# A graph attention layer followed by a gated state-space feed-forward block

A Trainium2 kernel in raw Bass, and a series of changes to it. Each change is traced through the code, then its result is given.

The 4096 nodes form NT = 32 row tiles, handled as NG = 8 groups of IT = 4 tiles and BLOCKS = 16 blocks per group. Sync loads adjacency blocks into four `adj_in` slots, the scalar engine turns them into edges with `sign`, the tensor engine turns them, and the vector engine writes int8 edge codes into one of two `code` buffers. The scalar engine (`maskA`) and the vector engine (`maskC`) make masks from the codes for the tensor engine's products, and each group's codes are spilled to `code_dram`. A second round loads those codes back through four slots of `code0` and carries each row tile through the state-space block. Each engine runs its own program, and counted semaphores such as `coded`, `spilled`, `signed` and `mm_done` order them.

## The inputs

The reference program's inputs, by name, type and shape:

~~~text
x: float32 [4096, 128]
adj: float32 [4096, 4096]
L0_gnn_h0: float32 [4096, 128]
L0_gnn_a: float32 [256, 1]
L0_gnn_temp: float32 [5]
L0_ffn_W_in: float32 [128, 644]
L0_ffn_conv_w: float32 [384, 4]
L0_ffn_conv_b: float32 [384]
L0_ffn_dt_bias: float32 [4]
L0_ffn_A_log: float32 [4]
L0_ffn_D: float32 [4]
L0_ffn_norm_w: float32 [256]
L0_ffn_W_out: float32 [256, 128]
L0_ffn_W_lin: float32 [128, 128]
L0_ffn_b_lin: float32 [128]
~~~

## The kernel

This version passes the check below. Parts that the changes do not touch are left out, as marked.

~~~python
from contextlib import ExitStack
import numpy as np
import concourse.bass as bass
from concourse import mybir
F32 = mybir.dt.float32
F32R = mybir.dt.float32r
BF16 = mybir.dt.bfloat16
I8 = mybir.dt.int8
ALU = mybir.AluOpType
ACT = mybir.ActivationFunctionType
AX_X = mybir.AxisListType.X
P = 128
SHIFT = 30.0
THRESH = 1e-06
EPS = 1e-05
HUGE = 1e30
FREE = 2.0
LINK = 127.0
SLOPE = 0.2
def gnn_ffn_kernel(nc, x, adj, h0, a, temp, W_in, conv_w, conv_b, dt_bias, A_log, D, norm_w, W_out, W_lin, b_lin, out):
    N, F = x.shape
    NT = N // P
    IT = 4
    NG = NT // IT
    JB = 8
    NB = NT // JB
    BLOCKS = IT * NB
    JH = NT // BLOCKS
    XC = F + 2
    MASKS = 4
    TRB = 4
    EDGE_SLOTS = 8
# ... lines 33 to 38 left out
    f1_dram = nc.dram_tensor("f1_tiles", (NT, P), F32, kind="Internal").ap()
    code_dram = nc.dram_tensor("edge_codes", (NT, P, NT * P), I8, kind="Internal").ap()
    with ExitStack() as ctx:
        def sb(name, shape, dt=F32):
            return ctx.enter_context(nc.sbuf_tensor(name, shape, dt))
        def sem(name):
            return ctx.enter_context(nc.semaphore(name))
        def psum(name, shape, dt=F32):
            return ctx.enter_context(nc.psum_tensor(name, shape, dt))
        def shared(name, shape, dt, then):
            with nc.sbuf_tensor(name, shape, dt) as first:
# ... lines 50 to 58 left out
        ROOM_R = 2 * 4 * P + 2 * P
# ... lines 60 to 99 left out
        def y_buffer(side):
            return ywork[:, side * JB * F:(side + 1) * JB * F].rearrange("p (t c) -> p t c", c=F)
# ... lines 102 to 107 left out
            def __init__(self, flat):
                self.flat, self.at = flat, 0
# ... lines 110 to 124 left out
        DI = W_out.shape[0]
        NH = dt_bias.shape[0]
        HD = DI // NH
        DS = (conv_w.shape[0] - DI) // 2
        TAPS = conv_w.shape[1]
        CB = conv_w.shape[0] // P
        KB = DI // P
# ... lines 132 to 192 left out
        S = {n: sem(n) for n in names}
        block = ctx.enter_context(nc.Block())
        R1 = NG * BLOCKS
        LEAD = 2
        SLOTS = 4
        STAGES = 5
        def wait(eng, name, value):
            if not isinstance(value, int) or value > 0:
                eng.wait_ge(S[name], value)
        def code_count(n, k, b):
            return (n - b - k * NB) + 16 if not isinstance(n, int) else (n - b - k * NB) // NB // SLOTS * 16 + 16
        def schedule(eng, slot):
            def fixed(s_):
                slot(s_, s_ % SLOTS, s_ < NT, s_ + 1 < NT, [0 <= s_ - d < NT for d in range(1, STAGES + 1)])
# ... lines 207 to 213 left out
        LAST = NT - 1
# ... lines 215 to 218 left out
        def in_banks(c):
            return (accA[0], accC[0]) if isinstance(c, int) and c >= NT - 2 else (ps[2], ps[3])
# ... lines 221 to 224 left out
        def mix_of(c):
            return wmix_last if isinstance(c, int) and c == LAST else wmix
        def x_turned(c):
            return accC[1][:, 3 * P:4 * P] if isinstance(c, int) and c == LAST else ps[0][:, 0:P]
# ... lines 229 to 232 left out
        def g_place(c):
            return accA[1][:, 0:P] if isinstance(c, int) and c >= NT - 3 else ps[1][:, 0:P]
# ... lines 235 to 238 left out
        XCH = 4
        TPC = NT // XCH
        def series(z):
            root = np.sqrt(z)
            return np.where(z > 1e-8, 2 * np.arctanh(root) / np.maximum(root, 1e-9), 2 + 2 * z / 3)
        top = 1.0 / 9.0
        points = top / 2 * (1 - np.cos(np.pi * (np.arange(64) + 0.5) / 64))
        log_c = [float(c) for c in np.polynomial.Polynomial.fit(points, series(points), 5, domain=[0, top]).convert().coef]
        def f1_bank(c):
            return accC[0] if c % 2 else accC[1]
        SPILL_AT = 2
        F1_AT = 13
        FIRST = [(0, 0), (0, 1), (0, 2), (1, 0), (1, 1), (0, 3), (1, 2), (1, 3)]
        Y2_AT = [[0, 1], [2, 3], [], [4, 5], [6, 7], [8, 9], [], [10, 11], [12, 13], [14, 15], [], [16, 17], [18, 19], [20, 21], [22], [23], [24, 25, 26, 27]]
        @block.sync
        def _(sp):
            def load_x(k):
                sp.dma_start(xn[:, k * TPC:(k + 1) * TPC, :], x_v[:, k * TPC:(k + 1) * TPC, :]).then_inc(S[f"x_in{k}"], 16)
            load_x(0)
            load_x(1)
            sp.dma_start(a2_row, a[F:2 * F].rearrange("f o -> o f").broadcast_to([P, F])).then_inc(S["small_in"], 16)
            sp.dma_start(a_col[:], a[0:F]).then_inc(S["small_in"], 16)
            load_x(2)
            load_x(3)
            def load_adj(G, h, wait=True):
                row = sp.snap(G) if not isinstance(G, int) else G
                if wait:
                    sp.wait_ge(S["signed"], G * BLOCKS + (h - 3))
                src = adj_v[bass.ds(row, 1), :, :, h * JH * P:(h + 1) * JH * P].rearrange("g p i j -> (g p) i j")
                sp.dma_start(adj_in[:, h % 4], src).then_inc(S[f"adj_in{h % 4}"], 16)
            for h in range(4):
                load_adj(0, h, wait=False)
            sp.dma_start(grow[:, 0:5], temp.rearrange("(o c) -> o c", o=1).broadcast_to([P, 5])).then_inc(S["temp_in"], 16)
            for h in range(4, BLOCKS):
                if h == F1_AT:
                    sp.wait_ge(S["f1_copied"], 8)
                    sp.dma_start(f1_dram.rearrange("(o t) i -> o (t i)", o=1), f1_rows[0:1, :]).then_inc(S["f1_out"], 16)
                if h == F1_AT + 1:
                    sp.wait_ge(S["f1_out"], 16)
                    sp.dma_start(f1_tiles, f1_dram).then_inc(S["f1_laid"], 16)
                load_adj(0, h)
            for h in range(BLOCKS):
                load_adj(1, h)
            with nc.sync.Fori(1, NG // 2) as u:
                for par in range(2):
                    for h in range(BLOCKS):
                        load_adj(u * 2 + par, h)
            def load_codes(T, k):
                row = sp.snap(T) if not isinstance(T, int) else T
                if not isinstance(T, int) or T >= SLOTS:
                    taken = sp.snap((T - SLOTS + 1) * NB + R1) if not isinstance(T, int) else (T - SLOTS + 1) * NB + R1 + (2 if T == SLOTS else 0)
                    sp.wait_ge(S["maskA_ready"], taken)
                    sp.wait_ge(S["maskC_ready"], taken)
                sp.dma_start(code0[:, k, :], code_dram[bass.ds(row, 1)].rearrange("i p j -> (i p) j")).then_inc(S[f"codes_in{k}"], 16)
            sp.wait_ge(S["spilled"], 16 * (NG - 1))
            sp.wait_ge(S["maskA_ready"], R1 - BLOCKS)
            sp.wait_ge(S["maskC_ready"], R1 - BLOCKS)
            for T in range(SLOTS - 1):
                load_codes(T, T)
            sp.wait_ge(S["mm_done"], R1 - NB + 1)
            zw = DI + CB * P
            sp.dma_start(w_zdt[:, 0:DI], W_in[:, 0:DI]).then_inc(S["w_in"], 16)
            sp.dma_start(w_zdt[:, DI:DI + NH], W_in[:, zw:zw + NH]).then_inc(S["w_in"], 16)
            sp.dma_start(w_xbc, W_in[:, DI:zw]).then_inc(S["w_in"], 16)
            sp.dma_start(w_out, W_out.rearrange("(k p) n -> p k n", p=P)).then_inc(S["w_in"], 16)
            sp.dma_start(w_lin, W_lin).then_inc(S["w_in"], 16)
            sp.dma_start(conv_wt, conv_w.rearrange("(k p) n -> p k n", p=P)).then_inc(S["w_in"], 16)
            sp.dma_start(conv_bt, conv_b.rearrange("(k p) -> p k", p=P), allow_slow_non_contiguous=True).then_inc(S["w_in"], 16)
            sp.dma_start(normw, norm_w.rearrange("(k p) -> p k", p=P), allow_slow_non_contiguous=True).then_inc(S["w_in"], 16)
            for dst, src, n in ((b_row, b_lin, P), (dt_b, dt_bias, NH), (a_row, A_log, NH)):
                sp.dma_start(dst, src.rearrange("(o c) -> o c", o=1).broadcast_to([P, n])).then_inc(S["w_in"], 16)
            heads_of = D.rearrange("(k h) -> h k", h=P // HD)
            for h in range(P // HD):
                sp.dma_start(d_col[h * HD:(h + 1) * HD], heads_of[h:h + 1].broadcast_to([HD, KB]),
                             allow_slow_non_contiguous=True).then_inc(S["w_in"], 16)
            def load_rows(T, k):
                row = sp.snap(T) if not isinstance(T, int) else T
                wait(sp, "base_done", T - 1)
                sp.dma_start(x_in[:, k], xt_v[bass.ds(row, 1)].rearrange("i p j -> (i p) j")).then_inc(S[f"rowx_in{k}"], 16)
                sp.dma_start(h0_in[:, k], h0_v[bass.ds(row, 1)].rearrange("i p j -> (i p) j")).then_inc(S[f"rowx_in{k}"], 16)
            def store(T, k):
                row = sp.snap(T) if not isinstance(T, int) else T
                sp.wait_ge(S["out_done"], T + 1)
                sp.dma_start(out_v[bass.ds(row, 1)].rearrange("i p j -> (i p) j"), outb[:, k]).then_inc(S[f"stored{k}"], 16)
            sp.wait_ge(S["spilled"], 16 * NG)
            sp.wait_ge(S["mm_done"], R1)
            load_rows(0, 0)
            def slot(s_, k, now, then, ok):
                if not isinstance(s_, int) or s_ + SLOTS - 1 < NT:
                    load_codes(s_ + (SLOTS - 1), (k + SLOTS - 1) % SLOTS)
                if then:
                    load_rows(s_ + 1, (k + 1) % 2)
                if ok[4]:
                    store(s_ - 5, (k - 1) % 2)
# ... lines 333 to 338 left out
        def _(pool):
            g = nc.gpsimd
            chain = [0]
            def link(ins):
                chain[0] += 1
                ins.then_inc(S["pch"], 1)
                pool.wait_ge(S["pch"], chain[0])
            def step_to(ins):
                chain[0] += 1
                ins.then_inc(S["pch"], 1)
            def end_chain():
                g.sem_clear(S["pch"])
                chain[0] = 0
# ... lines 352 to 363 left out
            for k in range(XCH):
# ... lines 365 to 367 left out
                if k < XCH - 1:
                    g.tensor_scalar(shift_mean[:, mine], mv[:, mine, 0], -1.0, None, ALU.mult)
                    link(g.tensor_tensor(rstd[:, mine], rstd[:, mine], consts[:, 0, mine], ALU.pow))
                    g.tensor_tensor(shift_mean[:, mine], shift_mean[:, mine], rstd[:, mine], ALU.mult).then_inc(S["rstd_done"], 1)
                else:
                    g.tensor_tensor(rstd[:, mine], rstd[:, mine], consts[:, 0, mine], ALU.pow).then_inc(S["rstd_done"], 1)
            end_chain()
            def y_product(q, side, prod):
# ... lines 376 to 426 left out
            def feature_sum(T):
                row = g.snap(T) if not isinstance(T, int) else T
                link(g.tensor_tensor(featsum[:], featsum[:], xn[:, bass.ds(row, 2), :], ALU.add))
# ... lines 430 to 440 left out
                def over_rows(i, j):
                    return coef[:, i:j].broadcast_to([P, t1 - t0])
# ... lines 443 to 473 left out
            def heads(ap, width):
                return ap.rearrange("p (h w) -> p h w", h=NH)
            def second_rstd(c):
# ... lines 477 to 479 left out
                link(g.tensor_tensor(tiny[:, 1, 1:2], tiny[:, 1, 0:1], consts[:, 0, 0:1], ALU.pow))
                g.tensor_scalar(tiny[:, 1, 2:3], tiny[:, 0, 0:1], tiny[:, 1, 1:2], -1.0, ALU.mult, ALU.mult).then_inc(S["rstd2"], 1)
            def split_dam(c, kc):
                wait(pool, "dt_ready", c + 1)
# ... lines 484 to 492 left out
                m.then_inc(S["dam_ready"], 1)
            def norm_scale(c):
                wait(pool, "ssq_ready", c + 1)
                wait(pool, "out_done", c)
                link(g.tensor_tensor(tiny[:, 6, 0:1], tiny[:, 6, 1:2], consts[:, 3, 0:1], ALU.add))
                g.tensor_tensor(tiny[:, 6, 2:3], tiny[:, 6, 0:1], consts[:, 0, 0:1], ALU.pow).then_inc(S["rs_ready"], 1)
            def decayed_state(c, kc):
                wait(pool, "exp_done", c + 1)
                wait(pool, "st_done", c)
                g.tensor_tensor(heads(pstate[0:DS], HD), heads(state[0:DS, kc], HD),
                                tiny[0:DS, 4 + kc, NH:2 * NH].unsqueeze(2).broadcast_to([DS, NH, HD]), ALU.mult).then_inc(S["ps_ready"], 1)
            def x1_with_bias(c, kt):
                wait(pool, "out_done", c - 3)
                g.tensor_tensor(x1b[:, kt], x1[:, kt % 2], b_row, ALU.add).then_inc(S["x1b_done"], 1)
            def slot(s_, k, now, then, ok):
                if ok[0]:
                    second_rstd(s_ - 1)
                if now:
                    base_of(s_, k)
                if isinstance(s_, int) and s_ == 1:
                    pool.wait_ge(S["last_feat"], 1)
                    base_scalars(NT - 2, NT)
                if ok[1]:
                    split_dam(s_ - 2, k % 2)
                if ok[3]:
                    norm_scale(s_ - 4)
                if isinstance(s_, int) and s_ == LAST:
                    return
                if ok[2]:
                    decayed_state(s_ - 3, (k - 3) % 2)
                if ok[0]:
                    x1_with_bias(s_ - 1, (k - 1) % SLOTS)
                end_chain()
# ... lines 526 to 543 left out
        def _(dve):
            v = nc.vector
            def statistics(k):
                dve.wait_ge(S[f"x_in{k}"], 16)
                for t in range(k * TPC, (k + 1) * TPC):
                    v.bn_stats(stats[:, t, :], xn[:, t, :]).then_inc(S["vch"], 1)
                for t in range(k * TPC, (k + 1) * TPC):
                    dve.wait_ge(S["vch"], t + 1)
                    last = v.bn_aggr(mv[:, t, :], stats[:, t, :])
                last.then_inc(S["stats_done"], 1)
            def normalise(k):
                dve.wait_ge(S["rstd_done"], k + 1)
                for t in range(k * TPC, (k + 1) * TPC):
                    v.tensor_scalar(xn[:, t, :], xn[:, t, :], mv[:, t, 0:1], rstd[:, t:t + 1], ALU.subtract, ALU.mult).then_inc(S["norm_late"], 1)
            def dots(k):
                for t in range(k * TPC, (k + 1) * TPC):
# ... lines 560 to 577 left out
            def biases():
                dve.wait_ge(S["spread_done"], 1)
                v.tensor_reduce(grow[:, 6:7], ps[3][:, 0:P], AX_X, ALU.max).then_inc(S["shift_done"], 1)
                dve.wait_ge(S["shift_done"], 1)
                dve.wait_ge(S["fmax_done"], 1)
# ... lines 583 to 586 left out
            def y_low_a(q):
                dve.wait_ge(S["yA_hi"], q + 1)
                v.tensor_tensor(Y[:, q * JB:(q + 1) * JB, 0, 1, 0:F], y_first(q, 0),
                                Y[:, q * JB:(q + 1) * JB, 0, 0, 0:F].bitcast(F32), ALU.subtract).then_inc(S["yA_done"], 1)
            def y2_low(t):
                for side in range(2):
                    dve.wait_ge(S["y2_hi"], 2 * t + side + 1)
                    y = y2_of(t, side)
                    v.scalar_tensor_tensor(out=y[:, 1], in0=xn[:, t, :], scalar=colw[:, side, t, 0:1], in1=y[:, 0].bitcast(F32),
                                           op0=ALU.mult, op1=ALU.subtract).then_inc(S["y2_done"], 1)
            def turned(jt):
                words = ps[jt // JH % TRB][:, :].bitcast(I8)
                return words.rearrange("p (i r y) -> p i r y", i=IT, y=4)[:, :, :, 2 + jt % JH]
            def codes(G, par, jt):
                n = G * NT + jt
                dve.wait_ge(S["tr_done"], n + 1)
                rows = bass.ds(v.snap(G * 512) if not isinstance(G, int) else G * 512, 512)
                v.scalar_tensor_tensor(
                    out=code[par][:, :, jt * P:(jt + 1) * P], in0=f1_rows[:, rows].rearrange("p (i r) -> p i r", i=IT),
                    scalar=neg_f2[:, jt:jt + 1], in1=turned(jt),
                    op0=ALU.is_le, op1=ALU.subtract).then_inc(S["coded"], 1)
            def mask_c(n, src, b):
                wait(dve, "mm_done", n - (MASKS - 1))
                v.tensor_scalar(maskC[:, b % MASKS], src, 1.0 - LINK, None, ALU.is_equal).then_inc(S["maskC_ready"], 1)
            def mask1(G, par, b):
                if b >= BLOCKS:
                    G, par, b = G + 1, 1 - par, b - BLOCKS
                it, ch = b // NB, b % NB
                dve.wait_ge(S["coded"], G * NT + (NT if it else (ch + 1) * JB))
                mask_c(G * BLOCKS + b, code[par][:, it, ch * JB * P:(ch + 1) * JB * P], b)
            def sum1(T, k):
                row = v.snap(T) if not isinstance(T, int) else T
                w = roww[:, bass.ds(row, 1), 1:2].rearrange("p a b -> p (a b)")
                dve.wait_ge(S["acc_read"], T + 1)
                wait(dve, "scaled_done", T - 1)
                both = accC[k][:, 0:2 * XC].rearrange("p (a b) -> p a b", a=2)
                v.scalar_tensor_tensor(out=ps_sum[:, k], in0=both, scalar=w, in1=acc_s[:, k], op0=ALU.mult, op1=ALU.add).then_inc(S["summed"], 1)
            def feat1(T, k):
                row = v.snap(T) if not isinstance(T, int) else T
                mine = xn[:, bass.ds(row, 1), :].rearrange("p a b -> p (a b)")
                wait(dve, "feat_done", T)
                dve.wait_ge(S["scaled_done"], T + 1)
                inside = chain[0] > 0
                link(v.scalar_tensor_tensor(out=fwork[:, 0], in0=mine, scalar=k_one[:, k], in1=scaled[:, k], op0=ALU.mult, op1=ALU.add))
                link(v.tensor_scalar(fwork[:, 1], fwork[:, 0], -THRESH, THRESH, ALU.max, ALU.min))
                v.tensor_tensor(mine, fwork[:, 0], fwork[:, 1], ALU.subtract).then_inc(S["feat_done"], 1)
                if inside:
                    dve.wait_ge(S["feat_done"], T + 1)
                else:
                    end_chain()
            def supertile(G, par, first=False, last=False):
                for b in range(BLOCKS):
                    it, ch = b // NB, b % NB
                    if not (last and b + LEAD >= BLOCKS):
                        mask1(G, par, b + LEAD)
                    if not last:
                        if b == 0:
                            wait(dve, "maskA_ready", G * BLOCKS)
                            wait(dve, "spilled", G * 16)
                        if first and b == 0:
                            dve.wait_ge(S["f1_copied"], 8)
                            dve.wait_ge(S["yC_done"], NB)
                            dve.wait_ge(S["yA_done"], NB)
                        for j in range(JH):
                            codes(G + 1, 1 - par, b * JH + j)
                    if ch == 2 and not (first and it < 1):
                        sum1(G * IT + (it - 1), (it - 1) % 2)
                    if ch == 2 and not (first and it < 2):
                        feat1(G * IT + (it - 2), it % 2)
            chain = [0]
            def step(ins):
                chain[0] += 1
                ins.then_inc(S["vch"], 1)
                return chain[0]
            def link(ins):
                dve.wait_ge(S["vch"], step(ins))
            def end_chain():
                if chain[0]:
                    dve.wait_ge(S["vch"], chain[0])
                    v.sem_clear(S["vch"])
                chain[0] = 0
# ... lines 668 to 672 left out
            for jt in range(NT):
# ... lines 674 to 681 left out
                if jt == 5:
                    dve.wait_ge(S["ycol_hi"], 1)
                    v.tensor_tensor(cols_lo, cols_w, cols_hi, ALU.subtract).then_inc(S["ycol_done"], 1)
                if jt % JB == JB - 1:
                    y_low_a(jt // JB)
# ... lines 687 to 694 left out
            def mask2(n, k, j):
                b = j % NB
                if isinstance(n, int) and n < 2 * NB:
                    T, ch = FIRST[n]
                    dve.wait_ge(S[f"codes_in{T}"], 16)
                    mask_c(n + R1, code0[:, T, ch * JB * P:(ch + 1) * JB * P], b)
                    return
                dve.wait_ge(S[f"codes_in{k}"], code_count(n, k, b))
                mask_c(n + R1, code0[:, k, b * JB * P:(b + 1) * JB * P], b)
            G = NG - 1
            for b in range(BLOCKS):
                it, ch = b // NB, b % NB
                if b + LEAD < BLOCKS:
                    mask1(G, 1, b + LEAD)
                else:
                    mask2(b + LEAD - BLOCKS, 0, b + LEAD - BLOCKS)
                if ch == (1 if it == IT - 1 else 2):
                    sum1(G * IT + (it - 1), (it - 1) % 2)
                if ch == 2 and it < IT - 1:
                    feat1(G * IT + (it - 2), it % 2)
                for t in Y2_AT[b]:
                    y2_low(t)
            mask2(2, 0, 2)
            for t in Y2_AT[BLOCKS]:
                y2_low(t)
            two = slice(NT - 2, NT)
            r_T, zn_T, rho_T = (row_out[:, two, i] for i in range(3))
            q_a, q_b = (hcol[:, 0, i:i + 2] for i in (0, 2))
            q_T, s_T, qz_T, rr_T, k_T = (hcol[:, 0, i:i + 2] for i in (4, 6, 8, 10, 12))
# ... lines 724 to 742 left out
            for i in range(2):
                made = step(v.tensor_scalar(fwork[:, i], xn[:, NT - 2 + i, :], k_T[:, i:i + 1], None, ALU.mult))
            dve.wait_ge(S["vch"], made)
            for i in range(2):
                made = step(v.scalar_tensor_tensor(out=fwork[:, i], in0=scaled[:, i], scalar=r_T[:, i:i + 1], in1=fwork[:, i], op0=ALU.mult, op1=ALU.add))
            dve.wait_ge(S["vch"], made)
            link(v.tensor_scalar(scaled[:], fwork[:], -THRESH, THRESH, ALU.max, ALU.min))
            v.tensor_tensor(xn[:, two, :], fwork[:], scaled[:], ALU.subtract).then_inc(S["last_feat"], 1)
            end_chain()
            for t in range(NT - 4, NT):
# ... lines 753 to 772 left out
            def heads(ap):
                return ap.rearrange("p (h w) -> p h w", h=NH)
# ... lines 775 to 894 left out
            def slot(s_, k, now, then, ok):
                def mask(j):
                    if isinstance(s_, int) and (s_ == 0 and j + LEAD < NB or s_ == 1 and j < LEAD):
                        return
                    if (now if j + LEAD < NB else then):
                        mask2(s_ * NB + (j + LEAD), (k + (j + LEAD) // NB) % SLOTS, j + LEAD)
                    if isinstance(s_, int) and s_ == 0 and j == NB - 1:
                        mask2(6, 1, 2)
                        mask2(7, 1, 3)
                k2 = k % 2
                kt = (k - 1) % 2
                if isinstance(s_, int) and s_ == 1:
                    second_mean()
                if ok[4]:
                    dve.wait_ge(S["p_o"], s_ - 4)
                if ok[3]:
                    masked = masked_g(s_ - 4)
                if ok[0]:
                    summed = sum_parts(s_ - 1, kt)
                if ok[3]:
                    mix(s_ - 4, masked)
                mask(0)
                if ok[0]:
                    update_x1(s_ - 1, kt, join_parts(summed))
                mask(1)
                if ok[4]:
                    output(s_ - 5, 1 - k2, (k - 1) % SLOTS)
                seen = moments(s_ - 1, kt) if ok[0] else None
                def between():
                    if seen is not None:
                        join_moments(seen)
                if ok[1]:
                    convolve(s_ - 2, k2, between, (s_ - 4, k2) if ok[3] else None)
                else:
                    between()
                if ok[3]:
                    y_gated(s_ - 4, k2)
                mask(2)
                if ok[1]:
                    make_gate(s_ - 2, k2)
                    make_xbc(s_ - 2, k2)
                mask(3)
                if isinstance(s_, int) and s_ == 0:
                    weights()
                if isinstance(s_, int) and s_ == 1:
                    weights_joined()
                end_chain()
            def drain():
                def nothing():
                    pass
# ... lines 945 to 978 left out
        def _(act):
            s = nc.scalar
            s.preload_act_table_set("exp_and_others")
            def sign(G, h, first=False):
                n = G * BLOCKS + h
                act.wait_ge(S[f"adj_in{h % 4}"], (G * 4 + (h // 4 + 1)) * 16)
                if not first:
                    wait(act, "tr_done", (n - EDGE_SLOTS + 1) * JH)
                pair = edges[:, h % EDGE_SLOTS].bitcast(I8).rearrange("p i (w e) -> p i e w", e=JH)
                s.activation(pair, adj_in[:, h % 4].rearrange("p i (e w) -> p i e w", e=JH), ACT.Relu, bias=FREE, scale=HUGE).then_inc(S["signed"], 1)
            def f1_copy(c):
                act.wait_ge(S["f1_done"], c + 1)
                s.copy(f1_rows[:, c * 512:(c + 1) * 512], f1_bank(c)[:, :]).then_inc(S["f1_copied"], 1)
            def normalise(k):
                act.wait_ge(S["rstd_done"], k + 1)
                for t in range(k * TPC, (k + 1) * TPC):
                    s.activation(xn[:, t, :], xn[:, t, :], ACT.Identity, bias=shift_mean[:, t:t + 1], scale=rstd[:, t:t + 1]).then_inc(S["norm_done"], 1)
            def turned_copy(q):
                act.wait_ge(S["xT_done"], q + 1)
                s.copy(xnT[:, q * 512:(q + 1) * 512], accA[q % 2][:, :]).then_inc(S["xT_copied"], 1)
# ... lines 999 to 1013 left out
            s.activation(colw[:, 0, :, 0], f2col[:], ACT.Exp, bias=grow[:, 7:8])
            s.activation(colw[:, 1, :, 0], f2col[:], ACT.Exp, bias=grow[:, 5:6], scale=SLOPE).then_inc(S["colw_done"], 1)
            turned_copy(7)
            sign(0, 4)
# ... lines 1018 to 1022 left out
            def y2_high(t):
                act.wait_ge(S["feat_done" if t < NT - 2 else "last_feat"], t + 1 if t < NT - 2 else 1)
                if t == 0:
                    act.wait_ge(S["signed"], NG * BLOCKS)
                if t == JB:
                    act.wait_ge(S["coded"], NG * NT)
                if t == 2 * JB:
                    act.wait_ge(S["tr_done"], NG * NT)
                if t == 3 * JB:
                    act.wait_ge(S["spilled"], NG * 16)
                if t >= 3 * JB:
                    used = R1 - BLOCKS + ((t - 3 * JB) // 2 + 1) * NB
                    act.wait_ge(S["maskA_ready"], used)
                    act.wait_ge(S["maskC_ready"], used)
                for side in range(2):
                    s.activation(y2_of(t, side)[:, 0], xn[:, t, :], ACT.Copy, scale=colw[:, side, t, 0:1]).then_inc(S["y2_hi"], 1)
            def mask_a(n, src, b):
                wait(act, "mm_done", n - (MASKS - 1))
                s.activation(maskA[:, b % MASKS], src, ACT.Relu, bias=1.0 - LINK, scale=-1.0).then_inc(S["maskA_ready"], 1)
            def mask1(G, par, b):
                if b >= BLOCKS:
                    G, par, b = G + 1, 1 - par, b - BLOCKS
                it, ch = b // NB, b % NB
                act.wait_ge(S["coded"], G * NT + (NT if it else (ch + 1) * JB))
                mask_a(G * BLOCKS + b, code[par][:, it, ch * JB * P:(ch + 1) * JB * P], b)
            def read_acc(T, k, cols, round_two=0):
                row = s.snap(T) if not isinstance(T, int) else T
                early = 2 if round_two and isinstance(T, int) and T == 0 else 0
                act.wait_ge(S["mm_done"], T * NB + (NB + early + round_two * R1))
                if round_two:
                    wait(act, "x1_done", T - 1)
                else:
                    wait(act, "scaled_done", T - 1)
                w = roww[:, bass.ds(row, 1), 0:1].rearrange("p a b -> p (a b)")
                src = accA[k][:, 0:2 * cols].rearrange("p (a b) -> p a b", a=2)
                if round_two:
                    s.mul(acc_s[:, k, :, 0:cols], src, w).then_inc(S["acc_read"], 1)
                else:
                    s.mul(acc_q[:, k], src[:, :, F + 1], w)
                    s.mul(acc_s[:, k, :, 0:F + 1], src[:, :, 0:F + 1], w).then_inc(S["acc_read"], 1)
            def spill(G, par, last):
                row = s.snap(G * IT) if not isinstance(G, int) else G * IT
                act.wait_ge(S["coded"], (G + 1) * NT + (0 if last else 1))
                s.dma_start(code_dram[bass.ds(row, IT)].rearrange("i p j -> p i j"), code[par][:]).then_inc(S["spilled"], 16)
            def supertile(G, par, first=False, last=False):
                for b in range(BLOCKS):
                    it, ch = b // NB, b % NB
                    if not last:
                        sign(G + 1, b)
                    if not (last and b + LEAD >= BLOCKS):
                        mask1(G, par, b + LEAD)
                    if b == SPILL_AT:
                        spill(G, par, last)
                    if ch == 1 and not (first and it == 0):
                        read_acc(G * IT + (it - 1), (it - 1) % 2, XC)
            f1_copy(1)
            f1_copy(2)
            y_high_one(0, 0)
            sign(0, 5)
            f1_copy(3)
            y_high_one(0, 1)
            f1_copy(4)
# ... lines 1085 to 1094 left out
            act.wait_ge(S["temp_in"], 16)
            s.activation(grow[:, 0:5], grow[:, 0:5], ACT.Exp, scale=-1.0).then_inc(S["coef_done"], 1)
            sign(0, 10)
            sign(0, 11)
# ... lines 1099 to 1111 left out
            s.activation(roww[:, :, 0], hcol[:, 0], ACT.Exp, bias=-SHIFT, scale=-1.0)
            s.activation(roww[:, :, 1], hcol[:, 1], ACT.Exp, scale=-1.0).then_inc(S["roww_done"], 1)
            supertile(0, 0, first=True)
            with s.Fori(0, NG // 2 - 1) as u:
                supertile(u * 2 + 1, 1)
                supertile(u * 2 + 2, 0)
            def mask2(n, k, j):
                b = j % NB
                if isinstance(n, int) and n < 2 * NB:
                    T, ch = FIRST[n]
                    act.wait_ge(S[f"codes_in{T}"], 16)
                    mask_a(n + R1, code0[:, T, ch * JB * P:(ch + 1) * JB * P], b)
                    return
                act.wait_ge(S[f"codes_in{k}"], code_count(n, k, b))
                mask_a(n + R1, code0[:, k, b * JB * P:(b + 1) * JB * P], b)
            G = NG - 1
            for b in range(BLOCKS):
                it, ch = b // NB, b % NB
                if b + LEAD < BLOCKS:
                    mask1(G, 1, b + LEAD)
                else:
                    mask2(b + LEAD - BLOCKS, 0, b + LEAD - BLOCKS)
                if ch == (0 if it == IT - 1 else 1):
                    read_acc(G * IT + (it - 1), (it - 1) % 2, XC)
                if b == BLOCKS - LEAD:
                    spill(G, 1, True)
                for t in Y2_AT[b]:
                    y2_high(t)
            mask2(2, 0, 2)
            for t in Y2_AT[BLOCKS][:-2]:
                y2_high(t)
            read_acc(NT - 1, 1, XC)
            for t in Y2_AT[BLOCKS][-2:]:
                y2_high(t)
            mask2(3, 0, 3)
            for t in range(NT - 4, NT):
                y2_high(t)
            def turn_c(c, kc):
                act.wait_ge(S["conv_ready"], c + 1)
                wait(act, "p_y", c - 1)
                s.copy(cT[0:DS, kc], xbc[DS:P, kc, CB - 1]).then_inc(S["cT_ready"], 1)
            def copy_xT(c):
                act.wait_ge(S["p_xT"], c + 1)
# ... lines 1155 to 1177 left out
            def exp_logit(c):
                act.wait_ge(S["nv_ready"], c + 1)
                wait(act, "dt_ready", c)
                s.activation(tiny[:, 10, 0:NH], tiny[:, 9, 0:NH], ACT.Exp).then_inc(S["ew_ready"], 1)
            def tanh_z(c):
                zdt, ztan, _, _ = in_buffers(c)
                act.wait_ge(S["zcopy"], c + 1)
                s.activation(ztan, zdt[:, 0:DI], ACT.Tanh).then_inc(S["zt_ready"], 1)
            def second_norm(c, kc):
                act.wait_ge(S["rstd2"], c + 1)
                wait(act, "p_xT", c - 1)
                s.activation(xn2[:, kc], x1[:, kc], ACT.Identity, bias=tiny[:, 1, 2:3], scale=tiny[:, 1, 1:2]).then_inc(S["xn2_ready"], 1)
            def tanh_conv(c):
                _, _, conv, gate_t = in_buffers(c)
                act.wait_ge(S["conv_pre"], c + 1)
                if not (isinstance(c, int) and c == LAST):
                    wait(act, "conv_ready", c)
                s.activation(gate_t, conv, ACT.Tanh).then_inc(S["ctan_ready"], 1)
            def decays(c, kc):
                act.wait_ge(S["p_cum"], c + 1)
                wait(act, "p_s", c)
                wait(act, "y_read", c - 1)
                wait(act, "ps_ready", c - 1)
                s.activation(tiny[:, 4 + kc, :], ps[2][:, 0:2 * NH], ACT.Exp)
                wait(act, "mix_ready", c)
                s.activation(expD, ps[3][:, 0:NH * P].rearrange("p (h w) -> p h w", h=NH), ACT.Exp).then_inc(S["exp_done"], 1)
                for h in range(NH):
                    m = s.activation(xdt[:, h * HD:(h + 1) * HD], ps[2][:, P + h * HD:P + (h + 1) * HD], ACT.Copy,
                                     scale=tiny[:, 2 + kc, h:h + 1])
                    m.then_inc(S["xl_ready"], 1)
            def decayed_x(c):
                s.copy(bl, ps[2][:, P + DI:P + DI + P]).then_inc(S["bl_ready"], 1)
                act.wait_ge(S["exp_done"], c + 1)
                act.wait_ge(S["xl_ready"], (c + 1) * NH)
                for h in range(NH):
                    last = s.activation(xdtd[:, h * HD:(h + 1) * HD], xdt[:, h * HD:(h + 1) * HD], ACT.Copy, scale=expD[:, h, P - 1:P])
                last.then_inc(S["xdt_ready"], 1)
            def copy_yT(c):
                act.wait_ge(S["p_yT"], c + 1)
                wait(act, "p_o", c)
                s.copy(yT, y_turned(c).rearrange("p (c w) -> p c w", c=KB)).then_inc(S["yT_ready"], 1)
            def sum_squares(c):
                wait(act, "rs_ready", c)
                act.wait_ge(S["yg_ready"], c + 1)
                wait(act, "ssq_ready", c)
                s.activation(junk, yg, ACT.Square, accum_out=tiny[:, 6, 1:2]).then_inc(S["ssq_ready"], 1)
            def slot(s_, k, now, then, ok):
                def mask(j):
                    if isinstance(s_, int) and (s_ == 0 and j + LEAD < NB or s_ == 1 and j < LEAD):
                        return
                    if (now if j + LEAD < NB else then):
                        mask2(s_ * NB + (j + LEAD), (k + (j + LEAD) // NB) % SLOTS, j + LEAD)
                    if isinstance(s_, int) and s_ == 0 and j == NB - 1:
                        mask2(6, 1, 2)
                        mask2(7, 1, 3)
                if ok[0]:
                    read_acc(s_ - 1, (k - 1) % 2, F, 1)
                if ok[2]:
                    turn_c(s_ - 3, (k - 3) % 2)
                if ok[1]:
                    copy_xT(s_ - 2)
                mask(0)
                if ok[1]:
                    read_inputs(s_ - 2, k % 2)
                    exp_logit(s_ - 2)
                mask(1)
                if ok[1]:
                    tanh_z(s_ - 2)
                mask(2)
                if ok[0]:
                    second_norm(s_ - 1, (k - 1) % 2)
                if ok[1]:
                    tanh_conv(s_ - 2)
                if ok[2]:
                    decays(s_ - 3, (k - 3) % 2)
                    decayed_x(s_ - 3)
                if ok[3]:
                    copy_yT(s_ - 4)
                    sum_squares(s_ - 4)
                mask(3)
                if isinstance(s_, int) and s_ == 0:
                    act.wait_ge(S["w_in"], 16 * 13)
                    s.activation(a_row, a_row, ACT.Exp).then_inc(S["w_ready"], 1)
# ... lines 1261 to 1292 left out
        def _(pe):
# ... lines 1294 to 1365 left out
            def supertile(G, par, first=False, last=False):
                for b in range(BLOCKS):
                    it, ch = b // NB, b % NB
                    if first and b < LEAD:
                        turn(G + 1, b)
                        continue
                    if first and b == NB:
                        pe.wait_ge(S["colmean_done"], 1)
                        pe.wait_ge(S["roww_done"], 1)
                    if ch == 0 and not (first and it < 2):
                        free_acc(G * IT + (it - 2))
                    products(G * BLOCKS + b, it % 2, b, ch, XC, 1 if first and it == 0 else None)
                    if not last:
                        turn(G + 1, b)
# ... lines 1380 to 1415 left out
            def feature_mean():
# ... lines 1417 to 1419 left out
                t_.matmul(ps[3][:, 0:F], ones[:], xn[:, NT - 2, :], start=False, stop=False)
                t_.matmul(ps[3][:, 0:F], ones[:], xn[:, NT - 1, :], start=False, stop=True).then_inc(S["ysum_done"], 1)
            def turn_xn2(c, kc, ys):
                pe.wait_ge(S["xn2_ready"], c + 1)
                wait(pe, "y_read", ys)
                t_.transpose(x_turned(c), xn2[:, kc], ident[:]).then_inc(S["p_xT"], 1)
            def inputs(c):
                first, second = in_banks(c)
# ... lines 1428 to 1432 left out
            def outputs_y(c, kc):
# ... lines 1434 to 1442 left out
                for kb in range(KB):
                    t_.matmul(ps[0][:, kb * P:(kb + 1) * P], xbc[:, kc, kb, :], skip_w[:, kb], start=True, stop=False)
                    for h in range(kb * P // HD, (kb + 1) * P // HD):
                        t_.matmul(ps[0][:, h * HD:(h + 1) * HD], mix_of(c)[:, h], xdt[:, h * HD:(h + 1) * HD], start=False,
                                  stop=h == (kb + 1) * P // HD - 1)
                t_.matmul(ps[0][:, DI:2 * DI], cT[:, kc], state[:, kc], start=True, stop=True).then_inc(S["p_y"], 1)
            def contribution(c):
                if isinstance(c, int) and c > NT - 4:
                    pe.wait_ge(S["xdt_ready"], c + 1)
                else:
                    wait(pe, "out_done", c)
                t_.matmul(ps[1][:, 0:DI], bl, xdtd, start=True, stop=True).then_inc(S["p_s"], 1)
            def cumulate(c, kc):
                da = tiny[:, 2 + kc, NH:2 * NH]
                pe.wait_ge(S["dam_ready"], c + 1)
                pe.wait_ge(S["conv_ready"], c + 1)
                t_.matmul(ps[2][:, 0:NH], upto, da, start=True, stop=True)
                t_.matmul(ps[2][:, NH:2 * NH], ones[:], da, start=True, stop=True)
                for half in range(2):
                    t_.matmul(ps[3][:, 0:NH * P], after, dam[:, half].rearrange("p h w -> p (h w)"), start=half == 0, stop=half == 1)
                for cb in range(CB):
                    m = t_.transpose(ps[2][:, (cb + 1) * P:(cb + 2) * P], xbc[:, kc, cb], ident[:])
                m.then_inc(S["p_cum"], 1)
            def turn_y(c):
                pe.wait_ge(S["yg_ready"], c + 1)
                for kb in range(KB):
                    m = t_.transpose(y_turned(c)[:, kb * P:(kb + 1) * P], yg[:, kb * P:(kb + 1) * P], ident[:])
                m.then_inc(S["p_yT"], 1)
            def b_times_c(c, kc):
                pe.wait_ge(S["conv_ready"], c + 1)
                pe.wait_ge(S["cT_ready"], c + 1)
                t_.matmul(g_place(c), xbc[:, kc, CB - 1, :], cT[:, kc], start=True, stop=True).then_inc(S["p_g"], 1)
            def outputs(c):
                pe.wait_ge(S["yT_ready"], c + 1)
# ... lines 1477 to 1576 left out
_INS = ['x', 'adj', 'L0_gnn_h0', 'L0_gnn_a', 'L0_gnn_temp', 'L0_ffn_W_in', 'L0_ffn_conv_w', 'L0_ffn_conv_b',
        'L0_ffn_dt_bias', 'L0_ffn_A_log', 'L0_ffn_D', 'L0_ffn_norm_w', 'L0_ffn_W_out', 'L0_ffn_W_lin', 'L0_ffn_b_lin']
_OUTS = [((4096, 128), 'float32')]
def kernel(**inputs):
# ... lines 1581 to 1586 left out
    for name in _INS:
        arr = _np.ascontiguousarray(inputs[name])
        arrays[f"in_{name}_dram"] = arr
        args.append(nc.dram_tensor(f"in_{name}_dram", arr.shape, _mybir.dt.from_np(arr.dtype), kind="ExternalInput").ap())
    for i, (shape, dtype) in enumerate(_OUTS):
        dt = _mybir.dt.from_np(_np.dtype(dtype))
        args.append(nc.dram_tensor(f"out_{i}_dram", shape, dt, kind="ExternalOutput").ap())
# ... lines 1594 to 1597 left out
~~~

## The check

Each version is built for the chip and then run in the instruction-level simulator with its race detector on. The run must end, and the outputs must be finite and agree with the reference within bounds. A version can fail by a data race (a PSUM bank conflict among them), a semaphore race, a deadlock, NaN or inf, wrong values, a read of memory that it has not written, or a refusal by the build. The simulator fills memory that was never written with NaN and refuses most reads of bytes that still belong to an earlier tile.

## Change 1, to the kernel above

~~~diff
--- before.py
+++ after.py
@@ -1133,8 +1133,6 @@
                     mask2(b + LEAD - BLOCKS, 0, b + LEAD - BLOCKS)
                 if ch == (0 if it == IT - 1 else 1):
                     read_acc(G * IT + (it - 1), (it - 1) % 2, XC)
-                if b == BLOCKS - LEAD:
-                    spill(G, 1, True)
                 for t in Y2_AT[b]:
                     y2_high(t)
             mask2(2, 0, 2)
~~~

The change removes the scalar engine's call `spill(G, 1, True)` in the loop over the last group, so that group's `code[1]` is no longer copied to `code_dram` there. Two things are to be checked: whether `spilled` still reaches the `16 * NG` that sync and `y2_high` wait for, and whether every row of `code_dram` that `load_codes` reads has been written.

`spill` is the printed place that adds to `spilled`, 16 per call. On the scalar queue `supertile(0, 0, first=True)` calls it once, and the three trips of `s.Fori(0, NG // 2 - 1)` call it twice each, for groups 1 to 6. Seven calls give 112. Both `16 * NG` in sync and `NG * 16` in `y2_high` are 128, and the removed call held the missing 16.

The scalar engine reaches its wait at t = 24, where `t == 3 * JB` and which opens `Y2_AT[BLOCKS]`. It stops ahead of `read_acc(NT - 1, 1, XC)`. Sync gets past `16 * (NG - 1)`, which is 112, loads three row tiles of codes, and parks at 128 ahead of `load_rows(0, 0)`. No queue holds another increment, so both stay parked and the engines that wait on them stop too.

Rows 28 to 31 of `code_dram` belong to group 7 and are now never written. That second fault stays hidden: `load_codes` asks for row 28 in slot 25, behind sync's parked wait. The deadlock comes first.

Verdict: it deadlocks.

Result: the version deadlocked.

~~~text
DeadlockException: Deadlock detected!
simulate(): machine quiescent with 14 timeline(s) still parked — deadlock:
  The program has branches, so an instruction said to be still to come may never run.
  Core 0: SP is stuck at I-411 (EventSemaphore, just before kernel.py:317): spilled (Sem152) is 112 and must be >= 128. Everything found on this core that adds to it has run; ACT I-5316 (DMACopy, kernel.py:1066) is the last in program order.
  Core 0: ACT is stuck at I-5658 (EventSemaphore, just before kernel.py:1038): spilled (Sem152) is 112 and must be >= 128. Everything found on 
~~~

## Change 2, to the kernel above

~~~diff
--- before.py
+++ after.py
@@ -1133,7 +1133,7 @@
                     mask2(b + LEAD - BLOCKS, 0, b + LEAD - BLOCKS)
                 if ch == (0 if it == IT - 1 else 1):
                     read_acc(G * IT + (it - 1), (it - 1) % 2, XC)
-                if b == BLOCKS - LEAD:
+                if b == SPILL_AT:
                     spill(G, 1, True)
                 for t in Y2_AT[b]:
                     y2_high(t)
~~~

The change issues the last group's `spill(G, 1, True)` at block `SPILL_AT` instead of block `BLOCKS - LEAD`. Two things are to be checked: whether `coded` can reach `NG * NT` while the scalar engine waits at that earlier block, and whether the preceding group's spill is complete before this one starts adding to `spilled`, so that sync's wait for `16 * (NG - 1)` proves that spill landed.

For G = 7 the call waits for `coded` at 256. Just ahead of it, at b = 2, `mask1(G, 1, b + LEAD)` makes block 4, where `it` is 1, and so already waits for `G * NT + NT`, also 256. The earlier call adds no wait that is not already met there, so the first place holds.

Group 6's spill brings `spilled` to 112, the value sync awaits in `sp.wait_ge(S["spilled"], 16 * (NG - 1))`. At block 14, `mask2` for n = 0 precedes the spill and waits for `codes_in0`, which sync raises only after passing that wait. By block 2 of this loop the scalar queue has waited on `coded`, `mm_done`, `scaled_done`, `feat_done` and `signed`, none of which sync raises after its wait, and not on `spilled`.

Group 7's spill can therefore add to `spilled` while sync still waits for 112. The Trainium skill's DMA page says each of the up to 16 engines that a transfer uses, 16 for 128 partitions, posts its own +1 and that two transfers sharing a semaphore can fill one another's count: 96 + 10 + 6 is 112 with six engines of group 6 unfinished. The wait no longer identifies its producer, which is a semaphore race.

Verdict: it fails with a semaphore race.

Result: the version failed with a semaphore race.

~~~text
SemaphoreRace: Activation (I-5540) increments semaphore 152:spilled from 112 to 128 and is not ordered after SP (I-392)'s wait for it >= 112, which can be met by Activation (I-5316) (incremented it to 112) and also by this update: on hardware the wait may pass after either.
~~~

## Change 3, to the kernel above

~~~diff
--- before.py
+++ after.py
@@ -246,7 +246,7 @@
         log_c = [float(c) for c in np.polynomial.Polynomial.fit(points, series(points), 5, domain=[0, top]).convert().coef]
         def f1_bank(c):
             return accC[0] if c % 2 else accC[1]
-        SPILL_AT = 2
+        SPILL_AT = (5, 8, 11, 14)
         F1_AT = 13
         FIRST = [(0, 0), (0, 1), (0, 2), (1, 0), (1, 1), (0, 3), (1, 2), (1, 3)]
         Y2_AT = [[0, 1], [2, 3], [], [4, 5], [6, 7], [8, 9], [], [10, 11], [12, 13], [14, 15], [], [16, 17], [18, 19], [20, 21], [22], [23], [24, 25, 26, 27]]
@@ -266,6 +266,10 @@
                     sp.wait_ge(S["signed"], G * BLOCKS + (h - 3))
                 src = adj_v[bass.ds(row, 1), :, :, h * JH * P:(h + 1) * JH * P].rearrange("g p i j -> (g p) i j")
                 sp.dma_start(adj_in[:, h % 4], src).then_inc(S[f"adj_in{h % 4}"], 16)
+            def spill(G, par, it):
+                row = sp.snap(G * IT + it) if not isinstance(G, int) else G * IT + it
+                sp.wait_ge(S["coded"], (G + 1) * NT)
+                sp.dma_start(code_dram[bass.ds(row, 1)].rearrange("i p j -> (i p) j"), code[par][:, it]).then_inc(S["spilled"], 16)
             for h in range(4):
                 load_adj(0, h, wait=False)
             sp.dma_start(grow[:, 0:5], temp.rearrange("(o c) -> o c", o=1).broadcast_to([P, 5])).then_inc(S["temp_in"], 16)
@@ -279,10 +283,14 @@
                 load_adj(0, h)
             for h in range(BLOCKS):
                 load_adj(1, h)
+                if h in SPILL_AT:
+                    spill(0, 0, SPILL_AT.index(h))
             with nc.sync.Fori(1, NG // 2) as u:
                 for par in range(2):
                     for h in range(BLOCKS):
                         load_adj(u * 2 + par, h)
+                        if h in SPILL_AT:
+                            spill(u * 2 + (par - 1), 1 - par, SPILL_AT.index(h))
             def load_codes(T, k):
                 row = sp.snap(T) if not isinstance(T, int) else T
                 if not isinstance(T, int) or T >= SLOTS:
@@ -290,11 +298,13 @@
                     sp.wait_ge(S["maskA_ready"], taken)
                     sp.wait_ge(S["maskC_ready"], taken)
                 sp.dma_start(code0[:, k, :], code_dram[bass.ds(row, 1)].rearrange("i p j -> (i p) j")).then_inc(S[f"codes_in{k}"], 16)
-            sp.wait_ge(S["spilled"], 16 * (NG - 1))
+            sp.wait_ge(S["spilled"], 16 * IT * (NG - 1))
             sp.wait_ge(S["maskA_ready"], R1 - BLOCKS)
             sp.wait_ge(S["maskC_ready"], R1 - BLOCKS)
             for T in range(SLOTS - 1):
                 load_codes(T, T)
+            for it in range(IT):
+                spill(NG - 1, 1, it)
             sp.wait_ge(S["mm_done"], R1 - NB + 1)
             zw = DI + CB * P
             sp.dma_start(w_zdt[:, 0:DI], W_in[:, 0:DI]).then_inc(S["w_in"], 16)
@@ -320,7 +330,7 @@
                 row = sp.snap(T) if not isinstance(T, int) else T
                 sp.wait_ge(S["out_done"], T + 1)
                 sp.dma_start(out_v[bass.ds(row, 1)].rearrange("i p j -> (i p) j"), outb[:, k]).then_inc(S[f"stored{k}"], 16)
-            sp.wait_ge(S["spilled"], 16 * NG)
+            sp.wait_ge(S["spilled"], 16 * IT * NG)
             sp.wait_ge(S["mm_done"], R1)
             load_rows(0, 0)
             def slot(s_, k, now, then, ok):
@@ -642,7 +652,7 @@
                     if not last:
                         if b == 0:
                             wait(dve, "maskA_ready", G * BLOCKS)
-                            wait(dve, "spilled", G * 16)
+                            wait(dve, "spilled", G * IT * 16)
                         if first and b == 0:
                             dve.wait_ge(S["f1_copied"], 8)
                             dve.wait_ge(S["yC_done"], NB)
@@ -1029,7 +1039,7 @@
                 if t == 2 * JB:
                     act.wait_ge(S["tr_done"], NG * NT)
                 if t == 3 * JB:
-                    act.wait_ge(S["spilled"], NG * 16)
+                    act.wait_ge(S["spilled"], NG * IT * 16)
                 if t >= 3 * JB:
                     used = R1 - BLOCKS + ((t - 3 * JB) // 2 + 1) * NB
                     act.wait_ge(S["maskA_ready"], used)
@@ -1060,10 +1070,6 @@
                 else:
                     s.mul(acc_q[:, k], src[:, :, F + 1], w)
                     s.mul(acc_s[:, k, :, 0:F + 1], src[:, :, 0:F + 1], w).then_inc(S["acc_read"], 1)
-            def spill(G, par, last):
-                row = s.snap(G * IT) if not isinstance(G, int) else G * IT
-                act.wait_ge(S["coded"], (G + 1) * NT + (0 if last else 1))
-                s.dma_start(code_dram[bass.ds(row, IT)].rearrange("i p j -> p i j"), code[par][:]).then_inc(S["spilled"], 16)
             def supertile(G, par, first=False, last=False):
                 for b in range(BLOCKS):
                     it, ch = b // NB, b % NB
@@ -1071,8 +1077,6 @@
                         sign(G + 1, b)
                     if not (last and b + LEAD >= BLOCKS):
                         mask1(G, par, b + LEAD)
-                    if b == SPILL_AT:
-                        spill(G, par, last)
                     if ch == 1 and not (first and it == 0):
                         read_acc(G * IT + (it - 1), (it - 1) % 2, XC)
             f1_copy(1)
@@ -1133,8 +1137,6 @@
                     mask2(b + LEAD - BLOCKS, 0, b + LEAD - BLOCKS)
                 if ch == (0 if it == IT - 1 else 1):
                     read_acc(G * IT + (it - 1), (it - 1) % 2, XC)
-                if b == BLOCKS - LEAD:
-                    spill(G, 1, True)
                 for t in Y2_AT[b]:
                     y2_high(t)
             mask2(2, 0, 2)
~~~

The change moves the spills from the scalar queue to the sync queue, one DMA per row tile, and scales the `spilled` thresholds by `IT`. Two things are to be checked: whether sync can wait on `coded` between `load_adj` calls without holding back work that `coded` needs, and whether each `spilled` threshold proves that the counted tiles have left `code[par]` and reached `code_dram`.

Sync issues all 16 loads of group G before any of group G + 1, and group G's first spill follows `load_adj` 5 of G + 1. It waits for `coded` at (G + 1) * 32. Those codes need group G's edges and the vector engine's wait for 64 * (G - 1); the loads and spills behind both are already issued. Sync withholds nothing that `coded` needs.

Four calls of 16 give 64 per group, so `G * IT * 16` counts every tile of groups 0 to G - 1 before `code[1 - par]` is rewritten. Before group G's first spill, `load_adj` 5 waits through `signed` for `sign` of block 1, which waits for that block's load. That load follows group G - 1's last spill on the same queue, both over 128 partitions and so 16 engines. By the Trainium skill's DMA page, an engine's increment lands after all its earlier writes. `spilled` therefore already holds 64 * G, and no new spill can stand in for an old one.

Sync's wait for 448 precedes group 7's spills, and its wait for 512 precedes `load_codes` of row 3 onward. Rows 0 to 2 are group 0's.

Verdict: it passes the check.

Result: the version passed the check.
